# A change to a kernel

A Trainium2 kernel in raw Bass. Each change is traced through the code before it is run; then its result is given, and at the end why.

## The inputs

From the reference program:

~~~python
kernel_name = 'mk_perceiver_d1_seqx_r2_0f4abe'
~~~

The reference program's inputs, by name, type and shape:

~~~text
x: float32 [16, 64, 512]
ctx_1024: float32 [16, 512, 512]
L0_xattn_Wq: float32 [512, 512]
L0_xattn_bq: float32 [512]
L0_xattn_Wk: float32 [512, 512]
L0_xattn_bk: float32 [512]
L0_xattn_Wv: float32 [512, 512]
L0_xattn_bv: float32 [512]
L0_attn_x_proj_w: float32 [1024, 512]
L0_attn_dt_proj_w: float32 [1024, 512]
L0_attn_dt_proj_b: float32 [1024]
L0_attn_A_log: float32 [1024, 16]
L0_attn_D: float32 [1024]
L0_attn_B_proj_w: float32 [16, 512]
L0_attn_C_proj_w: float32 [16, 512]
L0_attn_conv_w: float32 [1024, 1, 4]
L0_attn_conv_b: float32 [1024]
L0_attn_out_proj_w: float32 [512, 1024]
L0_ffn_gate_weight: float32 [16, 512]
L0_ffn_e_bias: float32 [16]
L0_ffn_gate_proj: float32 [16, 256, 512]
L0_ffn_up_proj: float32 [16, 256, 512]
L0_ffn_down_proj: float32 [16, 512, 256]
~~~

## The kernel

This version passes the check below. Parts that the changes do not touch are left out, as marked.

~~~python
from contextlib import ExitStack
import concourse.bass as bass
from concourse import mybir
# ... lines 4 to 9 stand in the diff
DC = D // P
T = 64
NB = 16
S_CTX = 512
KEYS = S_CTX // 2
KC = KEYS // P
G = 4
GB = NB // G
# ... lines 18 to 27 stand in the diff
Q = H * TI
QB = Q // P
DI = 1024
NBK = DI // P
NS = 16
SW = NBK * GT
TAPS = 4
E = 16
TOPK = 4
# ... lines 37 to 42 stand in the diff
C_BV = C_BQ + DC
C_DTB = C_BV + DC
C_CW = C_DTB + NBK
C_CB = C_CW + NBK * TAPS
C_D = C_CB + NBK
C_A = C_D + NBK
C_BK = C_A + NBK * NS
C_EB = C_BK + DC * H
C_T4 = C_EB + E
# ... lines 52 to 131 stand in the diff
        sw_in = sem("small_w_in")
        wq_in = sem("wq_in")
        wk_in = sem("wk_in")
        wv_in = sem("wv_in")
        ctxT_in = [sem(f"ctx_t_in{s}") for s in range(2)]
        ctxN_in = [sem(f"ctx_n_in{s}") for s in range(2)]
# ... lines 138 to 144 stand in the diff
        act_step = sem("act_step")
        dve_step = sem("dve_step")
        aexp = sem("a_exp")
# ... lines 148 to 151 left out
        nrm_rdy = sem("norm_ready")
        a_full = sem("bankA_full")
        a_free = sem("bankA_free")
        d_full = sem("bankD_full")
        d_free = sem("bankD_free")
# ... lines 157 to 167 left out
        sp_rdy = sem("softplus_ready")
        tanh_rdy = sem("tanh_ready")
        dl_rdy = sem("delta_ready")
# ... lines 171 to 190 stand in the diff
            return NORM_A + n // NU * GROUP_A + DC + DC * DC + 2 * (n % NU + 1)
        block = es.enter_context(nc.Block())
        @block.sync
        def _(sp):
            def load_ctx_t(n):
                if n < G * NU:
                    if n >= 2:
                        sp.wait_ge(s_full, n - 1)
                    sp.dma_start(ctxT[n % 2], ctx_t[n // 2, n % 2].rearrange("(c p) k -> p c k", p=P))\
                      .then_inc(ctxT_in[n % 2], 16)
            def load_ctx_n(n):
                if n < G * NU:
# ... lines 203 to 205 left out
                    sp.dma_start(ctxN[n % 2], rows[n % 2]).then_inc(ctxN_in[n % 2], 16)
            def load_proj(g):
                sp.wait_ge(x1_rdy, g + 1)
                sp.dma_start(xp, xp_t.rearrange("(c p) n -> p c n", p=P)).then_inc(xpw_in, 16)
                sp.dma_start(dtw, dt_t.rearrange("(c p) n -> p c n", p=P)).then_inc(dtw_in, 16)
            def store_bc(g):
                sp.wait_ge(bc_rdy, g + 1)
                sp.dma_start(bc_dram[g], bcT).then_inc(bc_out, 16)
                sp.wait_ge(bc_out, 16 * (g + 1))
            def load_bc(k):
                if k >= 2:
# ... lines 217 to 236 stand in the diff
            sp.dma_start(wq, wq_t.rearrange("(c p) e -> p c e", p=P)).then_inc(wq_in, 16)
            sp.dma_start(wkt, wk.rearrange("(c p) e -> p c e", p=P)).then_inc(wk_in, 16)
            load_ctx_t(0)
            load_ctx_t(1)
            load_ctx_n(0)
            sp.dma_start(wv, wv_t.rearrange("(c p) e -> p c e", p=P)).then_inc(wv_in, 16)
            sp.dma_start(xs[:, NT:, :], x_v[:, NT:, :]).then_inc(xr_in, 16)
            sp.dma_start(bcw, bc_t.rearrange("(c p) e -> p c e", p=P)).then_inc(sw_in, 16)
            sp.dma_start(gwt, gate_t.rearrange("(c p) e -> p c e", p=P)).then_inc(sw_in, 16)
            sp.dma_start(ow, ow_t.rearrange("(k p) d -> p k d", p=P)).then_inc(ow_in, 16)
# ... lines 247 to 253 left out
            for g in range(G - 1):
                for s in range(LEAD):
                    load_bc(g * NS + s + 2)
                for k in range(NU):
# ... lines 258 to 260 left out
                    load_bc(g * NS + LEAD + k + 2)
                load_proj(g + 1)
                for s in range(LEAD + NU + 2, NS):
                    load_bc(g * NS + s)
# ... lines 265 to 280 stand in the diff
            ja, jd, norms = Count(), Count(), Count()
            def job_a():
                if ja.n >= 2:
                    pe.wait_ge(a_free, ja.n - 1)
                ja.n += 1
                return bank[6 + (ja.n - 1) % 2]
            def job_d():
                if jd.n >= 2:
                    pe.wait_ge(d_free, jd.n - 1)
                jd.n += 1
                return bank[4 + (jd.n - 1) % 2]
# ... lines 292 to 300 stand in the diff
                    mm.then_inc(a_full, 1)
            def attn_prep(g):
                if g == 0:
                    pe.wait_ge(wq_in, 16)
                pe.wait_ge(a_free, ja.n)
                for m in range(DC):
                    b = job_a()
                    for c in range(DC):
                        mm = pe.matmul(b[:, 0:GT], wq[:, c, m * P:(m + 1) * P], xT[:, c, :],
                                       start=(c == 0), stop=(c == DC - 1))
                    mm.then_inc(a_full, 1)
                pe.wait_ge(a_free, ja.n)
                b = job_d()
                for m in range(DC):
                    mm = pe.matmul(b[0:H, 0:GT], par[:, C_BK + m * H:C_BK + (m + 1) * H], qT[:, m, :],
# ... lines 316 to 366 left out
            def attention(g):
# ... lines 368 to 388 left out
                for t in range(NT):
                    b = job_d()
                    for m in range(DC):
                        mm = pe.transpose(b[:, m * P:(m + 1) * P], qT[:, m, t * P:(t + 1) * P], ident)
                    mm.then_inc(d_full, 1)
            def projections(g):
# ... lines 395 to 398 left out
                for c in range(DC):
                    mm = pe.matmul(b[0:2 * NS, 0:GT], bcw[:, c, :], xT[:, c, :], start=(c == 0), stop=(c == DC - 1))
                mm.then_inc(a_full, 1)
                for w, landed in ((xp, xpw_in), (dtw, dtw_in)):
                    pe.wait_ge(landed, 16 * (g + 1))
                    for k in range(0, NBK, 2):
                        b = job_a()
                        for kk in range(2):
                            for c in range(DC):
                                mm = pe.matmul(b[:, kk * GT:(kk + 1) * GT], w[:, c, (k + kk) * P:(k + kk + 1) * P],
                                               xT[:, c, :], start=(c == 0), stop=(c == DC - 1))
                        mm.then_inc(a_full, 1)
# ... lines 411 to 418 stand in the diff
                    for k in range(NBK):
# ... lines 420 to 466 stand in the diff
            attention(0)
            norm_transposes(0, NT, 2)
            projections(0)
            norm_transposes(NT, NT, 0)
            for g in range(G - 1):
                attention(g + 1)
                norm_transposes(0, NT, 2 if g + 2 < G else 1)
                projections(g + 1)
# ... lines 475 to 485 stand in the diff
            def step(ins):
                chain.n += 1
                ins.then_inc(act_step, 1)
                act.wait_ge(act_step, chain.n)
            def job_a():
                ja.n += 1
                act.wait_ge(a_full, ja.n)
                return bank[6 + (ja.n - 1) % 2]
            def norm_std(n):
                norms.n += 1
                act.wait_ge(var_rdy, norms.n)
# ... lines 497 to 503 stand in the diff
                for m in range(DC):
                    b = job_a()
                    o = qT[:, m, :].rearrange("p (b two i) -> p b i two", two=2, i=TI)
                    act.activation(o, b[:, 0:GT].rearrange("p (b i two) -> p b i two", two=2, i=TI), ACT.Identity,
                                   bias=par[:, C_BQ + m:C_BQ + m + 1], scale=DH ** -0.5).then_inc(a_free, 1)
# ... lines 509 to 580 left out
            def scan_decay(g, j, first=0, end=NBK):
                n = g * NS + j
                if j == 0 and first == 0:
                    act.wait_ge(dl_rdy, g + 1)
                if n >= 2 and first == 0:
                    act.wait_ge(scan_rd, n - 1)
                for k in range(first, end):
                    c = C_A + k * NS + j
                    ins = act.activation(dA[n % 2][:, k * GT:(k + 1) * GT], dlt[g % 2][:, k, :], ACT.Exp,
                                         scale=par[:, c:c + 1])
                if end == NBK:
                    ins.then_inc(da_rdy, 1)
            def attention_units(g):
                for k in range(NU):
                    n = g * NU + k
                    exps(n)
                    if g > 0:
                        scan_decay(g - 1, LEAD + k + 2, 0, NBK // 2)
                    normalise(n)
                    if k >= 1:
                        keep_ctx(k - 1)
                    if g > 0:
# ... lines 603 to 618 stand in the diff
                norm_copy(xT, NT)
                proj_bc(g)
                for k in range(0, NBK, 2):
# ... lines 622 to 641 left out
            for g in range(G - 1):
                scan_decay(g, 0)
                scan_decay(g, 1)
                attn_prep(g + 1)
                attention_units(g + 1)
                attn_end()
# ... lines 648 to 663 stand in the diff
            def step(ins):
                chain.n += 1
                ins.then_inc(dve_step, 1)
                dve.wait_ge(dve_step, chain.n)
            def job_d():
                jd.n += 1
                dve.wait_ge(d_full, jd.n)
                return bank[4 + (jd.n - 1) % 2]
            def norm(tile0, n, slot):
                tiles = [xs[:, tile0 + t, :] for t in range(n)]
                for t in range(n):
                    step(dve.bn_stats(st_[:, 6 * t:6 * t + 6], tiles[t]))
                for t in range(n):
                    ins = dve.bn_aggr(mv[:, t, :], st_[:, 6 * t:6 * t + 6])
                norms.n += 1
                ins.then_inc(var_rdy, 1)
                dve.wait_ge(std_rdy, norms.n)
                step(dve.reciprocal(rstd[:, 0:n], rstd[:, 0:n]))
                for t in range(n):
                    ins = dve.tensor_scalar(nrm[:, slot + t, :], tiles[t], mv[:, t, 0:1], rstd[:, t:t + 1],
                                            ALU.subtract, ALU.mult)
                ins.then_inc(nrm_rdy, 1)
                dve.wait_ge(nrm_rdy, norms.n)
# ... lines 687 to 699 left out
            def add_tiles(g):
                for t in range(NT):
                    b = job_d()
                    tile = xs[:, g * NT + t, :]
                    dve.tensor_tensor(tile, tile, b[:, :], ALU.add).then_inc(d_free, 1)
                dve.wait_ge(d_free, jd.n)
# ... lines 706 to 730 left out
            def y_start(g):
                for k in range(NBK):
                    ins = dve.tensor_scalar(acc[:, k, :], th_tmp[:, k * GT:(k + 1) * GT], par[:, C_D + k:C_D + k + 1],
                                            0.5, ALU.mult, ALU.mult)
                step(ins)
                first = dlt[g % 2].rearrange("p k (b t) -> p (k b) t", t=T)[:, :, 0:1]
                dve.memset(first, RESET).then_inc(dl_rdy, 1)
                dve.wait_ge(dl_rdy, g + 1)
            def invert_sums(n):
# ... lines 740 to 787 stand in the diff
                dve.tensor_tensor(m[2], x0, x1, ALU.add)
                step(dve.tensor_tensor(m[3], x2, x3, ALU.add))
                step(dve.tensor_tensor(m[0], m[0], m[1], ALU.add))
                step(dve.tensor_tensor(m[2], m[2], m[3], ALU.max))
# ... lines 792 to 835 stand in the diff
                ins = dve.memset(xi[s][:, :, 0:TAPS - 1], 0.0)
            ins.then_inc(pad_rdy, 1)
            dve.wait_ge(par_in, 16)
            step(dve.tensor_scalar(par[:, C_BQ:C_BQ + DC], par[:, C_BQ:C_BQ + DC], DH ** -0.5, None, ALU.mult))
# ... lines 840 to 856 left out
            for g in range(G - 1):
# ... lines 858 to 867 left out
                dve.nop().then_inc(x1_rdy, 1)
# ... lines 869 to 871 left out
                for k in range(0, NBK, 2):
                    if LEAD + NU + 1 + k // 2 < NS:
                        scan_step(g, LEAD + NU + 1 + k // 2)
                    conv(g + 1, k)
# ... lines 876 to 886 stand in the diff
    from concourse.bass_utils import run_bass_kernel_spmd
    a = {k: np.asarray(v) for k, v in inputs.items()}
    def cols(v, n):
# ... lines 890 to 894 left out
    tie = [np.broadcast_to(np.tril(np.ones((n, n), np.float32), -1).reshape(1, -1), (P, n * n)) for n in (NG, E)]
# ... lines 896 to 900 left out
    ctx = a["ctx_1024"]
# ... lines 902 to 915 left out
    for name, v in data.items():
        v = np.ascontiguousarray(v)
        arrays[f"in_{name}"] = v
        args.append(nc.dram_tensor(f"in_{name}", v.shape, F32, kind="ExternalInput").ap())
    args.append(nc.dram_tensor("bc_scratch", (G, 2 * NS, GT), F32, kind="Internal").ap())
    args.append(nc.dram_tensor("out_0", (G * GT, D), F32, kind="ExternalOutput").ap())
# ... lines 922 to 924 left out
~~~

## The check

Each version is built for the chip and then run in the instruction-level simulator with its race detector on. The run must end, and the outputs must be finite and agree with the reference within bounds. A version can fail by a data race, a semaphore race, a deadlock, NaN or inf, wrong values, a read of memory that it has not written, or a refusal by the build. The simulator fills memory that was never written with NaN and refuses most reads of bytes that still belong to an earlier tile.

## Change 1, to the kernel above

~~~diff
--- before.py
+++ after.py
@@ -4,6 +4,7 @@
 ALU = mybir.AluOpType
 ACT = mybir.ActivationFunctionType
 F32 = mybir.dt.float32
+F32R = mybir.dt.float32r
 AX_X = mybir.AxisListType.X
 P = 128
 D = 512
@@ -18,10 +19,6 @@
 GT = GB * T
 NT = GT // P
 NU = 2 * GB
-HALVES = 2
-HG = G // HALVES
-HT = HG * GT
-HNT = HT // P
 TI = T // 2
 H = 8
 DH = D // H
@@ -37,6 +34,13 @@
 I = 256
 IC = I // P
 NG = 4
+PIECES = 3
+CA = G - 1
+JA = E * CA
+JOBS = JA + E
+SCAN_JOBS = 40
+OUT_JOB = SCAN_JOBS + 2
+BK_PER_NORM = 512 // (NT * P)
 EPS = 1e-5
 RESET = 1e30
 C_BQ = 0
@@ -52,80 +56,107 @@
 C_T16 = C_T4 + NG * NG
 C_ID = C_T16 + E * E
 C_END = C_ID + P
+def job(j):
+    return (j // CA, j // CA, j % CA) if j < JA else (E + j - JA, j - JA, G - 1)
+def first_job(c):
+    return c if c < CA else JA
+def x_item(j):
+    return j + 2 * min(j + 1, CA) + (2 if j >= JA else 0)
+def y_item(j):
+    return j + (1 if j >= OUT_JOB else 0)
+def split_at(k):
+    f = CA * k if k < E else JA + k - E
+    if k == 0:
+        return (-1, -1, -1)
+    if k <= E:
+        return (max(f - 4, -1), f - 3, f - 2)
+    return (f - 2, f - 2, f - 1)
+SPLITS = {}
+for _k in range(2 * E):
+    for _p, _j in enumerate(split_at(_k)):
+        SPLITS.setdefault(_j, []).append((_k, _p))
+SCAN_PARTS = 4
+def scan_parts(j):
+    return [(q // SCAN_PARTS, q % SCAN_PARTS) for q in range(NS * SCAN_PARTS)
+            if q * SCAN_JOBS // (NS * SCAN_PARTS) == j]
 def perceiver_block(nc, x, ctx_t, ctx_n, wq_t, wk, wv_t, xp_t, dt_t, bc_t, ow_t, gate_t,
                     eg_t, eu_t, ed_t, params, bc_dram, out):
     with ExitStack() as es:
-        def sb(name, cols):
-            return es.enter_context(nc.sbuf_tensor(name, [P, cols], F32))
+        def sb(name, cols, dtype=F32, stack=es):
+            return stack.enter_context(nc.sbuf_tensor(name, [P, cols], dtype))
         def sem(name):
             return es.enter_context(nc.semaphore(name))
         xs_ = sb("x_tokens", G * NT * D)
         xs = xs_[:, :].rearrange("p (n d) -> p n d", d=D)
-        nrm_ = sb("normed", HNT * D)
+        nrm_ = sb("normed", 2 * NT * D)
         nrm = nrm_[:, :].rearrange("p (n d) -> p n d", d=D)
         sb8 = nrm_[0:H, 0:NU * Q].rearrange("p (u h i) -> p u h i", u=NU, h=H)
         bcT = nrm_[0:2 * NS, 0:GT]
-        lg, sc, sfc, gs = (nrm_[:, 1024 + k * HNT * E:1024 + (k + 1) * HNT * E] for k in range(4))
-        comb_ = sb("comb", HNT * E)
+        comb_ = sb("comb", G * NT * E)
         xT_ = sb("normed_t", DC * GT)
         xT = xT_[:, :].rearrange("p (c t) -> p c t", c=DC)
-        qT_ = sb("q_t", DC * GT)
-        qT = qT_[:, :].rearrange("p (m t) -> p m t", m=DC)
-        QT_ = sb("queries_ctx", NU * DC * Q)
-        QT = QT_[:, :].rearrange("p (u c q) -> p u c q", u=NU, c=DC)
-        dtw = QT_[:, 0:4096].rearrange("p (c n) -> p c n", c=DC)
-        xp = QT_[:, 4096:8192].rearrange("p (c n) -> p c n", c=DC)
-        sp_tmp = QT_[:, 0:SW]
-        th_tmp = QT_[:, SW:2 * SW]
-        MW = 2 * DC * I + IC * D
-        eg = [QT_[:, s * MW:s * MW + 1024].rearrange("p (c i) -> p c i", c=DC) for s in range(2)]
-        eu = [QT_[:, s * MW + 1024:s * MW + 2048].rearrange("p (c i) -> p c i", c=DC) for s in range(2)]
-        ed = [QT_[:, s * MW + 2048:s * MW + 3072].rearrange("p (c d) -> p c d", c=IC) for s in range(2)]
-        ctx_ = sb("ctx", 2 * (DC * KEYS + KC * D))
-        ctxT = [ctx_[:, s * 2048:s * 2048 + 1024].rearrange("p (c k) -> p c k", c=DC) for s in range(2)]
-        ctxN = [ctx_[:, s * 2048 + 1024:s * 2048 + 2048].rearrange("p (j d) -> p j d", j=KC) for s in range(2)]
         ow_ = sb("out_w", NBK * D)
         ow = ow_[:, :].rearrange("p (k d) -> p k d", k=NBK)
-        pp_ = sb("probs", 4 * QB * KEYS)
-        prob = [pp_[:, s * 512:(s + 1) * 512].rearrange("p (b k) -> p b k", b=QB) for s in range(2)]
-        probT = [pp_[:, 1024 + s * 512:1536 + s * 512].rearrange("p (j q) -> p j q", j=KC) for s in range(2)]
-        rk1 = pp_[:, 0:1024]
-        rk2 = pp_[:, 1024:2048]
-        w_ = sb("attn_weights", 3 * DC * D)
-        wq, wkt, wv = (w_[:, k * 2048:(k + 1) * 2048].rearrange("p (c d) -> p c d", c=DC) for k in range(3))
-        xTm = w_[:, 0:2048].rearrange("p (c t) -> p c t", c=DC)
-        th = [w_[:, 2048 + s * 512:2560 + s * 512] for s in range(2)]
-        hc = [w_[:, 3072 + s * 1024:4096 + s * 1024].rearrange("p (i t) -> p i t", i=IC) for s in range(2)]
         dA_ = sb("decay", 2 * SW)
         dA = [dA_[:, s * SW:(s + 1) * SW] for s in range(2)]
         hs_ = sb("state", SW)
         acc_ = sb("y_acc", SW)
-        del_ = sb("delta", 2 * SW)
-        u_ = sb("u", 2 * SW)
         acc = acc_[:, :].rearrange("p (k t) -> p k t", k=NBK)
-        del_s = [del_[:, s * SW:(s + 1) * SW] for s in range(2)]
-        u_s = [u_[:, s * SW:(s + 1) * SW] for s in range(2)]
-        dlt, u = ([a.rearrange("p (k t) -> p k t", k=NBK) for a in v] for v in (del_s, u_s))
+        del_1 = sb("delta_odd", SW)
+        u_1 = sb("u_odd", SW)
         bcs_ = sb("bc_bcast", 4 * GT)
         bcs = [bcs_[:, s * 2 * GT:(s + 1) * 2 * GT].rearrange("p (w t) -> p w t", w=2) for s in range(2)]
-        XP = GB * (T + TAPS - 1)
-        xi_ = sb("conv_in", 2 * 2 * XP)
-        xi = [xi_[:, s * 2 * XP:(s + 1) * 2 * XP].rearrange("p (k t) -> p k t", t=T + TAPS - 1) for s in range(2)]
         par = sb("params", C_END)
-        bcw_ = sb("bc_weights", DC * 2 * NS)
-        bcw = bcw_[:, :].rearrange("p (c n) -> p c n", c=DC)
         gwt_ = sb("gate_weights", DC * E)
         gwt = gwt_[:, :].rearrange("p (c n) -> p c n", c=DC)
         ident = par[:, C_ID:C_ID + P]
-        st_ = sb("stats", 6 * HNT)
-        mv_ = sb("mean_var", 2 * HNT)
+        st_ = sb("stats", 6 * NT)
+        mv_ = sb("mean_var", 2 * NT)
         mv = mv_[:, :].rearrange("p (n k) -> p n k", k=2)
-        rstd = sb("rstd", HNT)
+        rstd = sb("rstd", NT)
         nmax = sb("neg_max", 2 * QB)
         rsum = sb("row_sum", 2 * QB)
         ones8 = sb("ones", 1)
         epsc = sb("eps", 1)
+        with ExitStack() as early:
+            ctx_ = sb("ctx", 2 * (DC * KEYS + KC * D), stack=early)
+            ctxT = [ctx_[:, s * 2048:s * 2048 + 1024].rearrange("p (c k) -> p c k", c=DC) for s in range(2)]
+            ctxN = [ctx_[:, s * 2048 + 1024:s * 2048 + 2048].rearrange("p (j d) -> p j d", j=KC) for s in range(2)]
+            w_ = sb("attn_weights", 3 * DC * D, stack=early)
+            wq, wkt, wv = (w_[:, k * 2048:(k + 1) * 2048].rearrange("p (c d) -> p c d", c=DC) for k in range(3))
+            pp_ = sb("probs", 4 * QB * KEYS, stack=early)
+            prob = [pp_[:, s * 512:(s + 1) * 512].rearrange("p (b k) -> p b k", b=QB) for s in range(2)]
+            probT = [pp_[:, 1024 + s * 512:1536 + s * 512].rearrange("p (j q) -> p j q", j=KC) for s in range(2)]
+            qT_ = sb("q_t", DC * GT, stack=early)
+            qT = qT_[:, :].rearrange("p (m t) -> p m t", m=DC)
+            del_0 = sb("delta_even", SW, stack=early)
+            u_0 = sb("u_even", SW, stack=early)
+            XP = GB * (T + TAPS - 1)
+            xi_ = sb("conv_in", 2 * 2 * XP, stack=early)
+            xi = [xi_[:, s * 2 * XP:(s + 1) * 2 * XP].rearrange("p (k t) -> p k t", t=T + TAPS - 1) for s in range(2)]
+            bcw_ = sb("bc_weights", DC * 2 * NS, stack=early)
+            bcw = bcw_[:, :].rearrange("p (c n) -> p c n", c=DC)
+            QT_ = sb("queries_ctx", NU * DC * Q, stack=early)
+            QT = QT_[:, :].rearrange("p (u c q) -> p u c q", u=NU, c=DC)
+            dtw = QT_[:, 0:4096].rearrange("p (c n) -> p c n", c=DC)
+            xp = QT_[:, 4096:8192].rearrange("p (c n) -> p c n", c=DC)
+            sp_tmp = QT_[:, 0:SW]
+            th_tmp = QT_[:, SW:2 * SW]
+        del_s = [del_0[:, :], del_1[:, :]]
+        u_s = [u_0[:, :], u_1[:, :]]
+        dlt, u = ([a.rearrange("p (k t) -> p k t", k=NBK) for a in v] for v in (del_s, u_s))
+        raw = [sb(f"raw_w{p}", 1024)[:, :] for p in range(PIECES)]
+        w_hi, w_lo = ([[sb(f"w_{n}{p}_{s}", 1024, F32R)[:, :].rearrange("p (c i) -> p c i", c=IC if p == 2 else DC)
+                        for s in range(2)] for p in range(PIECES)] for n in ("hi", "lo"))
+        xm_hi, xm_lo = ([sb(f"x_{n}_{s}", DC * GT, F32R)[:, :] for s in range(CA)] for n in ("hi", "lo"))
+        h_hi, h_lo = ([sb(f"hidden_{n}_{s}", IC * GT, F32R)[:, :] for s in range(2)] for n in ("hi", "lo"))
+        th = [sb(f"tanh_{s}", IC * GT)[:, :] for s in range(2)]
+        hid = [sb(f"hidden_{s}", IC * GT)[:, :] for s in range(2)]
+        lg, sc, sfc, gs = (sb(f"route_{n}", NT * E)[:, :] for n in ("rank", "score", "choice", "group"))
+        rk1, rk2 = (nrm_[:, k * 512:(k + 1) * 512] for k in range(2))
         bank = [es.enter_context(nc.psum_tensor(f"bank{i}", [P, 512], F32)) for i in range(8)]
+        X = [(bank[0], bank[1]), (bank[2], bank[3])]
+        Y = [(bank[4], bank[5]), (bank[6], bank[7])]
         par_in = sem("params_in")
         x_in = sem("x_in")
         xr_in = sem("x_rest_in")
@@ -138,7 +169,7 @@
         dtw_in = sem("dt_w_in")
         xpw_in = sem("xp_w_in")
         ow_in = sem("out_w_in")
-        ew_in = [sem(f"expert_w_in{s}") for s in range(2)]
+        raw_in = [sem(f"raw_w_in{p}") for p in range(PIECES)]
         bc_in = [sem(f"bc_in{s}") for s in range(2)]
         bc_out = sem("bc_written")
         out_done = sem("out_done")
@@ -171,20 +202,26 @@
         da_rdy = sem("decay_ready")
         scan_rd = sem("decay_read")
         step_done = sem("scan_step_done")
-        gu_full = sem("gate_up_full")
+        w_hi_rdy = [sem(f"w_hi_ready{p}") for p in range(PIECES)]
+        w_rdy = [sem(f"w_split{p}") for p in range(PIECES)]
+        xt_rdy = sem("experts_x_t_ready")
+        xm_rdy = sem("experts_x_split")
+        lg_rdy = sem("logits_ready")
+        x_full = sem("x_pair_full")
+        x_free = sem("x_pair_free")
         th_rdy = sem("tanh_gate_ready")
-        h_rdy = sem("hidden_ready")
-        y_full = sem("y_full")
-        y_free = sem("y_free")
+        o_rdy = sem("hidden_ready")
+        h_hi_rdy = sem("hidden_hi_ready")
+        h_rdy = sem("hidden_split")
+        y_full = sem("y_pair_full")
+        y_free = sem("y_pair_free")
         out_rdy = sem("out_ready")
         LEAD = 5
-        NORM_A = DC * NT // HNT
+        NORM_A = DC // BK_PER_NORM
         ATTN_A = DC + DC * DC + 2 * NU + DC
         PROJ_A = 1 + NBK
         GROUP_A = 2 * NORM_A + ATTN_A + PROJ_A
         CONV_JOBS = [NORM_A + ATTN_A + NORM_A + 1 + g * GROUP_A for g in range(G)]
-        last = CONV_JOBS[G - 1] + NBK
-        ROUTE_JOBS = [last + (DC + 1) * (h + 1) for h in range(HALVES)]
         class Count:
             n = 0
         def ctx_read(n):
@@ -217,20 +254,19 @@
                     sp.wait_ge(step_done, k - 1)
                 src = bc_dram[k // NS].rearrange("(w s) t -> s w t", w=2)[k % NS]
                 sp.dma_start(bcs[k % 2], src.unsqueeze(0).to_broadcast([P, 2, GT])).then_inc(bc_in[k % 2], 16)
-            def load_expert(k):
-                if k < HALVES * E:
-                    e = k % E
-                    if k < 2:
+            def load_raw(k, p):
+                if k < 2 * E:
+                    if k == 0:
                         sp.wait_ge(dl_rdy, G)
                     else:
-                        sp.wait_ge(y_full, HNT * (k - 1))
-                    sp.dma_start(eg[k % 2], eg_t[e].rearrange("(c p) i -> p c i", p=P)).then_inc(ew_in[k % 2], 16)
-                    sp.dma_start(eu[k % 2], eu_t[e].rearrange("(c p) i -> p c i", p=P)).then_inc(ew_in[k % 2], 16)
-                    sp.dma_start(ed[k % 2], ed_t[e].rearrange("(c p) d -> p c d", p=P)).then_inc(ew_in[k % 2], 16)
-            def store_out(h):
-                sp.wait_ge(out_rdy, h + 1)
-                sp.dma_start(out[h * HT:(h + 1) * HT].rearrange("(n p) d -> p n d", p=P),
-                             xs[:, h * HNT:(h + 1) * HNT, :]).then_inc(out_done, 16)
+                        sp.wait_ge(w_rdy[p], k)
+                    w = (eg_t, eu_t, ed_t)[p][k % E]
+                    sp.dma_start(raw[p].rearrange("p (c i) -> p c i", c=IC if p == 2 else DC),
+                                 w.rearrange("(c p) i -> p c i", p=P)).then_inc(raw_in[p], 16)
+            def store_out(first, end, ready):
+                sp.wait_ge(out_rdy, ready)
+                sp.dma_start(out[first * P:end * P].rearrange("(n p) d -> p n d", p=P), xs[:, first:end, :])\
+                  .then_inc(out_done, 16)
             sp.dma_start(par[:, :], params).then_inc(par_in, 16)
             x_v = x.rearrange("(n p) d -> p n d", p=P)
             sp.dma_start(xs[:, 0:NT, :], x_v[:, 0:NT, :]).then_inc(x_in, 16)
@@ -265,16 +301,16 @@
                 store_bc(g + 1)
                 load_bc((g + 1) * NS)
                 load_bc((g + 1) * NS + 1)
-            load_expert(0)
-            load_expert(1)
-            for e in range(E):
-                load_expert(e + 2)
-                if e + 2 < NS:
-                    load_bc((G - 1) * NS + e + 2)
-            store_out(0)
-            for e in range(E):
-                load_expert(E + e + 2)
-            store_out(1)
+            for p in range(PIECES):
+                load_raw(0, p)
+            for j in range(-1, JOBS):
+                for k, p in SPLITS.get(j, []):
+                    load_raw(k + 1, p)
+                for state, part in scan_parts(j):
+                    if part == SCAN_PARTS - 1 and state + 2 < NS:
+                        load_bc((G - 1) * NS + state + 2)
+            store_out(0, CA * NT, 1)
+            store_out(CA * NT, G * NT, 2)
             sp.wait_ge(out_done, 32)
         @block.tensor
         def _(pe):
@@ -292,9 +328,9 @@
             def norm_transposes(first, n, new):
                 norms.n += new
                 pe.wait_ge(nrm_rdy, norms.n)
-                for c0 in range(0, DC, HNT // n):
+                for c0 in range(0, DC, BK_PER_NORM):
                     b = job_a()
-                    for c in range(HNT // n):
+                    for c in range(BK_PER_NORM):
                         for t in range(n):
                             mm = pe.transpose(b[:, (c * n + t) * P:(c * n + t + 1) * P],
                                               nrm[:, first + t, (c0 + c) * P:(c0 + c + 1) * P], ident)
@@ -411,8 +447,6 @@
             def out_proj(g):
                 if g == 0:
                     pe.wait_ge(ow_in, 16)
-                if g == G - 1:
-                    pe.wait_ge(y_free, HNT * E)
                 pe.wait_ge(step_done, NS * (g + 1))
                 for t in range(NT):
                     b = job_d()
@@ -420,47 +454,66 @@
                         mm = pe.matmul(b[:, :], acc[:, k, t * P:(t + 1) * P], ow[:, k, :],
                                        start=(k == 0), stop=(k == NBK - 1))
                     mm.then_inc(d_full, 1)
-            def route():
-                norm_transposes(0, HNT, 1)
-                pe.wait_ge(a_free, ja.n)
-                b = job_a()
-                for t in range(HNT):
-                    for c in range(DC):
-                        mm = pe.matmul(b[:, t * E:(t + 1) * E], xTm[:, c, t * P:(t + 1) * P], gwt[:, c, :],
-                                       start=(c == 0), stop=(c == DC - 1))
-                mm.then_inc(a_full, 1)
-            def gate_up(n):
-                k, i = n // IC, n % IC
-                if i == 0:
-                    pe.wait_ge(ew_in[k % 2], 48 * (k // 2 + 1))
+            def x_pair(n):
                 if n >= 2:
-                    pe.wait_ge(h_rdy, n - 1)
-                for w, o in ((eg, 0), (eu, 1)):
-                    for c in range(DC):
-                        mm = pe.matmul(bank[2 * (n % 2) + o][:, :], w[k % 2][:, c, i * P:(i + 1) * P], xTm[:, c, :],
-                                       start=(c == 0), stop=(c == DC - 1))
-                mm.then_inc(gu_full, 1)
-            def down(k):
-                pe.wait_ge(h_rdy, IC * (k + 1))
-                if k % E > 0:
-                    pe.wait_ge(y_free, HNT * k)
-                else:
-                    pe.wait_ge(d_free, jd.n)
-                    pe.wait_ge(a_free, ja.n)
-                for t in range(HNT):
+                    pe.wait_ge(x_free, n - 1)
+                return X[n % 2]
+            def prepare(c):
+                n = x_item(first_job(c)) - 2
+                b = x_pair(n)
+                norms.n += 1
+                pe.wait_ge(nrm_rdy, norms.n)
+                for k in range(DC):
+                    for t in range(NT):
+                        o = (k % BK_PER_NORM * NT + t) * P
+                        mm = pe.transpose(b[k // BK_PER_NORM][:, o:o + P], nrm[:, c % 2 * NT + t, k * P:(k + 1) * P], ident)
+                mm.then_inc(x_full, 1)
+                b = x_pair(n + 1)
+                pe.wait_ge(xt_rdy, c + 1)
+                for t in range(NT):
+                    for k in range(DC):
+                        mm = pe.matmul(b[0][:, t * E:(t + 1) * E], xT[:, k, t * P:(t + 1) * P], gwt[:, k, :],
+                                       start=(k == 0), stop=(k == DC - 1))
+                mm.then_inc(x_full, 1)
+            def split_matmul(o, w, x, chunks):
+                terms = [(a, b, k) for a, b in ((0, 0), (0, 1), (1, 0)) for k in range(chunks)]
+                for q, (a, b, k) in enumerate(terms):
+                    mm = pe.matmul(o, w[a](k), x[b](k), start=(q == 0), stop=(q == len(terms) - 1))
+                return mm
+            def gate_up(j):
+                k, e, c = job(j)
+                b = x_pair(x_item(j))
+                if first_job(c) == j:
+                    pe.wait_ge(xm_rdy, c + 1)
+                xm = [(lambda q, v=v: v[c % CA][:, q * GT:(q + 1) * GT]) for v in (xm_hi, xm_lo)]
+                for p in range(2):
+                    pe.wait_ge(w_rdy[p], k + 1)
                     for i in range(IC):
-                        mm = pe.matmul(bank[4 + t][:, :], hc[k % 2][:, i, t * P:(t + 1) * P], ed[k % 2][:, i, :],
-                                       start=(i == 0), stop=(i == IC - 1))
-                    mm.then_inc(y_full, 1)
-            def experts(h):
-                gate_up(h * E * IC)
-                gate_up(h * E * IC + 1)
-                for k in range(h * E, (h + 1) * E):
-                    if (k + 1) % E:
-                        gate_up(IC * (k + 1))
-                    down(k)
-                    if (k + 1) % E:
-                        gate_up(IC * (k + 1) + 1)
+                        w = [(lambda q, v=v: v[p][k % 2][:, q, i * P:(i + 1) * P]) for v in (w_hi, w_lo)]
+                        mm = split_matmul(b[p][:, i * GT:(i + 1) * GT], w, xm, DC)
+                mm.then_inc(x_full, 1)
+            def y_pair(n):
+                if n >= 2:
+                    pe.wait_ge(y_free, n - 1)
+                return Y[n % 2]
+            def down(j):
+                k, e, c = job(j)
+                b = y_pair(y_item(j))
+                pe.wait_ge(w_rdy[2], k + 1)
+                pe.wait_ge(h_rdy, j + 1)
+                for t in range(NT):
+                    hp = [(lambda q, v=v: v[j % 2][:, q * GT + t * P:q * GT + (t + 1) * P]) for v in (h_hi, h_lo)]
+                    w = [(lambda q, v=v: v[2][k % 2][:, q, :]) for v in (w_hi, w_lo)]
+                    mm = split_matmul(b[t][:, :], hp, w, IC)
+                mm.then_inc(y_full, 1)
+            def last_out_proj():
+                b = y_pair(y_item(OUT_JOB) - 1)
+                pe.wait_ge(step_done, NS * G)
+                for t in range(NT):
+                    for k in range(NBK):
+                        mm = pe.matmul(b[t][:, :], acc[:, k, t * P:(t + 1) * P], ow[:, k, :],
+                                       start=(k == 0), stop=(k == NBK - 1))
+                mm.then_inc(y_full, 1)
             pe.wait_ge(par_in, 16)
             pe.wait_ge(ones_rdy, 1)
             norm_transposes(0, NT, 1)
@@ -475,11 +528,17 @@
                 if g + 2 < G:
                     norm_transposes(NT, NT, 0)
                 out_proj(g)
-            route()
-            experts(0)
-            out_proj(G - 1)
-            route()
-            experts(1)
+            pe.wait_ge(d_free, jd.n)
+            pe.wait_ge(a_free, ja.n)
+            for j in range(-2, JOBS):
+                if j + 2 < JOBS:
+                    if first_job(job(j + 2)[2]) == j + 2:
+                        prepare(job(j + 2)[2])
+                    gate_up(j + 2)
+                if j == OUT_JOB:
+                    last_out_proj()
+                if j >= 0:
+                    down(j)
         @block.scalar
         def _(act):
             ja, chain, norms = Count(), Count(), Count()
@@ -497,7 +556,7 @@
                 act.activation(rstd[:, 0:n], mv[:, 0:n, 1], ACT.Sqrt, bias=epsc[:, 0:1]).then_inc(std_rdy, 1)
             def norm_copy(dst, n):
                 flat = dst.rearrange("p c t -> p (c t)")
-                for c in range(DC * n // HNT):
+                for c in range(DC // BK_PER_NORM):
                     b = job_a()
                     act.activation(flat[:, c * 512:(c + 1) * 512], b[:, :], ACT.Copy).then_inc(a_free, 1)
             def attn_prep(g):
@@ -603,16 +662,37 @@
                         scan_decay(g - 1, LEAD + k + 2, NBK // 2)
                     copy_probs(n)
                 keep_ctx(NU - 1)
-            def gate_tanh(n):
-                act.wait_ge(gu_full, n + 1)
-                if n >= 2:
-                    act.wait_ge(h_rdy, n - 1)
-                act.activation(th[n % 2], bank[2 * (n % 2)][:, :], ACT.Tanh, scale=0.5).then_inc(th_rdy, 1)
-            def route():
-                norm_std(HNT)
-                norm_copy(xTm, HNT)
-                b = job_a()
-                act.activation(lg, b[:, 0:HNT * E], ACT.Exp, scale=-1.0).then_inc(a_free, 1)
+            def split_hi(k, p):
+                act.wait_ge(raw_in[p], 16 * (k + 1))
+                if k >= 2:
+                    last = CA * (k - 1) - 1 if k - 2 < E else JA + k - 2 - E
+                    if p < 2:
+                        act.wait_ge(x_full, x_item(last) + 1)
+                    else:
+                        act.wait_ge(y_full, y_item(last) + 1)
+                act.activation(w_hi[p][k % 2].rearrange("p c i -> p (c i)"), raw[p], ACT.Copy).then_inc(w_hi_rdy[p], 1)
+            def prepare(c):
+                n = x_item(first_job(c)) - 2
+                act.wait_ge(x_full, n + 1)
+                for k in range(2):
+                    ins = act.activation(xT_[:, k * 512:(k + 1) * 512], X[n % 2][k][:, :], ACT.Copy)
+                    ins = act.activation(xm_hi[c % CA][:, k * 512:(k + 1) * 512], X[n % 2][k][:, :], ACT.Copy)
+                ins.then_inc(xt_rdy, 1)
+                if c + 1 < CA:
+                    norm_std(NT)
+                act.wait_ge(x_full, n + 2)
+                act.activation(lg, X[(n + 1) % 2][0][:, 0:NT * E], ACT.Exp, scale=-1.0).then_inc(lg_rdy, 1)
+            def gate_tanh(j):
+                n = x_item(j)
+                act.wait_ge(x_full, n + 1)
+                if j >= 2:
+                    act.wait_ge(o_rdy, j - 1)
+                act.activation(th[j % 2], X[n % 2][0][:, :], ACT.Tanh, scale=0.5).then_inc(th_rdy, 1)
+            def hidden_hi(j):
+                act.wait_ge(o_rdy, j + 1)
+                if j >= 2:
+                    act.wait_ge(y_full, y_item(j - 2) + 1)
+                act.activation(h_hi[j % 2], hid[j % 2], ACT.Copy).then_inc(h_hi_rdy, 1)
             def projections(g):
                 late = list(range(LEAD + NU + 2, NS)) if g > 0 else []
                 norm_std(NT)
@@ -648,16 +728,28 @@
                 if g + 2 < G:
                     norm_std(NT)
                 projections(g + 1)
-            route()
             scan_decay(G - 1, 0)
             scan_decay(G - 1, 1)
-            for n in range(E * IC):
-                gate_tanh(n)
-                if n % IC == 1 and n // IC + 2 < NS:
-                    scan_decay(G - 1, n // IC + 2)
-            route()
-            for n in range(E * IC, 2 * E * IC):
-                gate_tanh(n)
+            act.wait_ge(dl_rdy, G)
+            norm_std(NT)
+            for j in range(-1, JOBS):
+                if j + 1 < JOBS and first_job(job(j + 1)[2]) == j + 1:
+                    prepare(job(j + 1)[2])
+                early = [kp for kp in SPLITS.get(j, []) if kp[1] < 2 or kp[0] <= E]
+                for k, p in early:
+                    split_hi(k, p)
+                if j + 1 < JOBS:
+                    gate_tanh(j + 1)
+                if j == OUT_JOB + 1:
+                    norm_std(NT)
+                if j >= 0:
+                    hidden_hi(j)
+                for k, p in SPLITS.get(j, []):
+                    if (k, p) not in early:
+                        split_hi(k, p)
+                for state, part in scan_parts(j):
+                    if part == 1 and state + 2 < NS:
+                        scan_decay(G - 1, state + 2)
         @block.vector
         def _(dve):
             jd, chain, norms = Count(), Count(), Count()
@@ -740,48 +832,63 @@
                 dve.wait_ge(p_exp, n + 1)
                 rs = rsum[:, n % 2 * QB:(n % 2 + 1) * QB]
                 dve.reciprocal(rs, rs).then_inc(sum_rdy, 1)
-            def scan_step(g, j, unit=None):
+            def scan_step(g, j, unit=None, parts=range(SCAN_PARTS)):
                 n = g * NS + j
                 h = hs_[:, :]
                 h3 = h.rearrange("p (k t) -> p k t", k=NBK)
                 bs, cs = (bcs[n % 2][:, w, :].unsqueeze(1).to_broadcast([P, NBK, GT]) for w in range(2))
-                dve.wait_ge(bc_in[n % 2], 16 * (n // 2 + 1))
-                step(dve.tensor_tensor(h3, u[g % 2], bs, ALU.mult))
+                if 0 in parts:
+                    dve.wait_ge(bc_in[n % 2], 16 * (n // 2 + 1))
+                    step(dve.tensor_tensor(h3, u[g % 2], bs, ALU.mult))
                 if unit is not None:
                     invert_sums(unit)
-                dve.wait_ge(da_rdy, n + 1)
-                dve.tensor_tensor_scan(h, dA[n % 2], h, 0.0, ALU.mult, ALU.add).then_inc(scan_rd, 1)
-                dve.wait_ge(scan_rd, n + 1)
-                step(dve.tensor_tensor(h3, h3, cs, ALU.mult))
-                dve.tensor_tensor(acc_[:, :], acc_[:, :], h, ALU.add).then_inc(step_done, 1)
-                dve.wait_ge(step_done, n + 1)
+                if 1 in parts:
+                    dve.wait_ge(da_rdy, n + 1)
+                    dve.tensor_tensor_scan(h, dA[n % 2], h, 0.0, ALU.mult, ALU.add).then_inc(scan_rd, 1)
+                    dve.wait_ge(scan_rd, n + 1)
+                if 2 in parts:
+                    step(dve.tensor_tensor(h3, h3, cs, ALU.mult))
+                if 3 in parts:
+                    dve.tensor_tensor(acc_[:, :], acc_[:, :], h, ALU.add).then_inc(step_done, 1)
+                    dve.wait_ge(step_done, n + 1)
             def rank(out, v, n, tie):
-                gt = rk1[:, 0:HNT * n * n].rearrange("p (t i j) -> p t i j", t=HNT, i=n)
-                eq = rk2[:, 0:HNT * n * n].rearrange("p (t i j) -> p t i j", t=HNT, i=n)
-                for t in range(HNT):
+                gt = rk1[:, 0:NT * n * n].rearrange("p (t i j) -> p t i j", t=NT, i=n)
+                eq = rk2[:, 0:NT * n * n].rearrange("p (t i j) -> p t i j", t=NT, i=n)
+                for t in range(NT):
                     mine = v[:, t, :].unsqueeze(2).to_broadcast([P, n, n])
                     other = v[:, t, :].unsqueeze(1).to_broadcast([P, n, n])
                     dve.tensor_tensor(gt[:, t], other, mine, ALU.is_gt)
                     ins = dve.tensor_tensor(eq[:, t], other, mine, ALU.is_equal)
                 step(ins)
-                ties = tie.unsqueeze(1).to_broadcast([P, HNT, n * n])
-                flat = [r[:, 0:HNT * n * n].rearrange("p (t q) -> p t q", t=HNT) for r in (rk1, rk2)]
+                ties = tie.unsqueeze(1).to_broadcast([P, NT, n * n])
+                flat = [r[:, 0:NT * n * n].rearrange("p (t q) -> p t q", t=NT) for r in (rk1, rk2)]
                 step(dve.tensor_tensor(flat[1], flat[1], ties, ALU.mult))
                 step(dve.tensor_tensor(flat[0], flat[0], flat[1], ALU.add))
-                step(dve.tensor_reduce(out, rk1[:, 0:HNT * n * n].rearrange("p (r j) -> p r j", j=n), AX_X, ALU.add))
-            def route(h):
-                if h == 0:
+                step(dve.tensor_reduce(out, rk1[:, 0:NT * n * n].rearrange("p (r j) -> p r j", j=n), AX_X, ALU.add))
+            def prepare_norm(c):
+                if c == 0:
                     dve.wait_ge(bc_out, 16 * G)
-                norm(h * HNT, HNT, 0)
-                dve.wait_ge(a_free, ROUTE_JOBS[h])
+                norm(c * NT, NT, c % 2 * NT)
+            def prepare_input(c):
+                n = x_item(first_job(c)) - 2
+                dve.wait_ge(xt_rdy, c + 1)
+                for k in range(2):
+                    v = slice(k * 512, (k + 1) * 512)
+                    ins = dve.tensor_tensor(xm_lo[c % CA][:, v], X[n % 2][k][:, :], xm_hi[c % CA][:, v], ALU.subtract)
+                ins.then_inc(x_free, 1)
+                dve.wait_ge(x_free, n + 1)
+                dve.nop().then_inc(xm_rdy, 1)
+            def route(c):
+                dve.wait_ge(lg_rdy, c + 1)
+                dve.nop().then_inc(x_free, 1)
                 tie4, tie16 = par[:, C_T4:C_T4 + NG * NG], par[:, C_T16:C_T16 + E * E]
-                eb = par[:, C_EB:C_EB + E].unsqueeze(1).to_broadcast([P, HNT, E])
+                eb = par[:, C_EB:C_EB + E].unsqueeze(1).to_broadcast([P, NT, E])
                 step(dve.tensor_scalar(sc, lg, 1.0, None, ALU.add))
                 step(dve.reciprocal(sc, sc))
-                tiles = lambda v: v.rearrange("p (t e) -> p t e", t=HNT)
+                tiles = lambda v: v.rearrange("p (t e) -> p t e", t=NT)
                 step(dve.tensor_tensor(tiles(sfc), tiles(sc), eb, ALU.add))
                 f = sfc.rearrange("p (r k) -> p r k", k=E // NG)
-                m = [gs[:, k * HNT * NG:(k + 1) * HNT * NG] for k in range(4)]
+                m = [gs[:, k * NT * NG:(k + 1) * NT * NG] for k in range(4)]
                 x0, x1, x2, x3 = (f[:, :, k] for k in range(4))
                 dve.tensor_tensor(m[0], x0, x1, ALU.max)
                 dve.tensor_tensor(m[1], x2, x3, ALU.max)
@@ -792,44 +899,50 @@
                 step(dve.tensor_tensor(m[0], m[0], m[2], ALU.max))
                 rank(m[1], tiles(m[0]), NG, tie4)
                 step(dve.tensor_scalar(m[1], m[1], 2.0, None, ALU.is_lt))
-                step(dve.tensor_tensor(f, f, m[1].unsqueeze(2).to_broadcast([P, HNT * NG, E // NG]), ALU.mult))
+                step(dve.tensor_tensor(f, f, m[1].unsqueeze(2).to_broadcast([P, NT * NG, E // NG]), ALU.mult))
                 rank(lg, tiles(sfc), E, tie16)
                 step(dve.tensor_scalar(lg, lg, float(TOPK), None, ALU.is_lt))
                 step(dve.tensor_tensor(sc, sc, lg, ALU.mult))
-                den = gs[:, 0:HNT]
+                den = gs[:, 0:NT]
                 step(dve.tensor_reduce(den, tiles(sc), AX_X, ALU.add))
                 step(dve.tensor_scalar(den, den, 1e-20, None, ALU.add))
                 step(dve.reciprocal(den, den))
                 step(dve.tensor_scalar(den, den, 0.5, None, ALU.mult))
-                step(dve.tensor_tensor(tiles(comb_[:, :]), tiles(sc), den.unsqueeze(2).to_broadcast([P, HNT, E]), ALU.mult))
-            def hidden(n):
-                k, i = n // IC, n % IC
-                dve.wait_ge(th_rdy, n + 1)
-                if i == 0 and k >= 2:
-                    dve.wait_ge(y_full, HNT * (k - 1))
-                o = hc[k % 2][:, i, :]
-                step(dve.scalar_tensor_tensor(out=o, in0=th[n % 2], scalar=1.0, in1=bank[2 * (n % 2)][:, :],
-                                              op0=ALU.add, op1=ALU.mult))
-                dve.tensor_tensor(o, o, bank[2 * (n % 2) + 1][:, :], ALU.mult).then_inc(h_rdy, 1)
-            def add_expert(k):
-                for t in range(HNT):
-                    tile = xs[:, (k // E) * HNT + t, :]
-                    dve.wait_ge(y_full, HNT * k + t + 1)
-                    dve.scalar_tensor_tensor(out=tile, in0=bank[4 + t][:, :], scalar=comb_[:, t * E + k % E:t * E + k % E + 1],
-                                             in1=tile, op0=ALU.mult, op1=ALU.add).then_inc(y_free, 1)
-                dve.wait_ge(y_free, HNT * (k + 1))
-            def experts(h):
-                hidden(h * E * IC)
-                hidden(h * E * IC + 1)
-                for k in range(h * E, (h + 1) * E):
-                    if h == 0:
-                        scan_step(G - 1, k)
-                    if (k + 1) % E:
-                        hidden(IC * (k + 1))
-                    add_expert(k)
-                    if (k + 1) % E:
-                        hidden(IC * (k + 1) + 1)
-                dve.nop().then_inc(out_rdy, 1)
+                step(dve.tensor_tensor(tiles(comb_[:, c * NT * E:(c + 1) * NT * E]), tiles(sc), den.unsqueeze(2).to_broadcast([P, NT, E]), ALU.mult))
+            def split_lo(k, p):
+                dve.wait_ge(w_hi_rdy[p], k + 1)
+                flat = [v[p][k % 2].rearrange("p c i -> p (c i)") for v in (w_hi, w_lo)]
+                dve.tensor_tensor(flat[1], raw[p], flat[0], ALU.subtract).then_inc(w_rdy[p], 1)
+            def hidden(j):
+                b = X[x_item(j) % 2]
+                dve.wait_ge(th_rdy, j + 1)
+                o = hid[j % 2]
+                step(dve.scalar_tensor_tensor(out=o, in0=th[j % 2], scalar=1.0, in1=b[0][:, :], op0=ALU.add, op1=ALU.mult))
+                dve.tensor_tensor(o, o, b[1][:, :], ALU.mult).then_inc(x_free, 1)
+                dve.wait_ge(x_free, x_item(j) + 1)
+                dve.nop().then_inc(o_rdy, 1)
+            def hidden_lo(j):
+                dve.wait_ge(h_hi_rdy, j + 1)
+                dve.tensor_tensor(h_lo[j % 2], hid[j % 2], h_hi[j % 2], ALU.subtract).then_inc(h_rdy, 1)
+            def add_expert(j):
+                k, e, c = job(j)
+                n = y_item(j)
+                dve.wait_ge(y_full, n + 1)
+                for t in range(NT):
+                    tile = xs[:, c * NT + t, :]
+                    w = (c * NT + t) * E + e
+                    ins = dve.scalar_tensor_tensor(out=tile, in0=Y[n % 2][t][:, :], scalar=comb_[:, w:w + 1],
+                                                   in1=tile, op0=ALU.mult, op1=ALU.add)
+                ins.then_inc(y_free, 1)
+                dve.wait_ge(y_free, n + 1)
+            def add_last_scan():
+                n = y_item(OUT_JOB) - 1
+                dve.wait_ge(y_full, n + 1)
+                for t in range(NT):
+                    tile = xs[:, CA * NT + t, :]
+                    ins = dve.tensor_tensor(tile, tile, Y[n % 2][t][:, :], ALU.add)
+                ins.then_inc(y_free, 1)
+                dve.wait_ge(y_free, n + 1)
             dve.memset(epsc[:, :], EPS)
             dve.memset(ones8[:, :], 1.0).then_inc(ones_rdy, 1)
             for s in range(2):
@@ -876,11 +989,38 @@
                 scan_inputs(g + 1)
                 add_tiles(g)
                 y_start(g + 1)
-            route(0)
-            experts(0)
-            add_tiles(G - 1)
-            route(1)
-            experts(1)
+            prepare_norm(0)
+            for j in range(-1, JOBS):
+                if j + 1 < JOBS and first_job(job(j + 1)[2]) == j + 1:
+                    c = job(j + 1)[2]
+                    prepare_input(c)
+                    if c + 1 < CA:
+                        prepare_norm(c + 1)
+                    route(c)
+                early = [kp for kp in SPLITS.get(j, []) if kp[1] < 2 or kp[0] <= E]
+                for k, p in early:
+                    split_lo(k, p)
+                if j + 1 < JOBS:
+                    hidden(j + 1)
+                parts = scan_parts(j)
+                for state, part in parts[:1]:
+                    scan_step(G - 1, state, parts=(part,))
+                if j - 1 == OUT_JOB:
+                    add_last_scan()
+                    prepare_norm(G - 1)
+                if j >= 1:
+                    add_expert(j - 1)
+                if j - 1 == JA - 1:
+                    dve.nop().then_inc(out_rdy, 1)
+                if j >= 0:
+                    hidden_lo(j)
+                for k, p in SPLITS.get(j, []):
+                    if (k, p) not in early:
+                        split_lo(k, p)
+                for state, part in parts[1:]:
+                    scan_step(G - 1, state, parts=(part,))
+            add_expert(JOBS - 1)
+            dve.nop().then_inc(out_rdy, 1)
 def kernel(**inputs):
     import numpy as np
     import concourse.bacc as bacc
~~~

### Trace

1. Hunks in order.
- Constants: `F32R`; half constants removed; `PIECES=3`, `CA=3`, `JA=48`, `JOBS=64`, `OUT_JOB=42`, `BK_PER_NORM=2`; `job`, `x_item`, `y_item`, `SPLITS`, `scan_parts`.
- SBUF: attention tensors, `del_0`, `u_0` move to stack `early`. Later tensors are `raw`, `w_hi/lo`, `xm_hi/lo`, `h_hi/lo`, `th`, `hid`, `lg/sc/sfc/gs`. `rk1`, `rk2` move into `nrm_`. `X` is banks 0-3, `Y` banks 4-7.
- Semaphores: `raw_in`, `w_hi_rdy`, `w_rdy`, `xt_rdy`, `xm_rdy`, `lg_rdy`, `x_full/free`, `o_rdy`, `h_hi_rdy`; `NORM_A` restated.
- SP: `load_raw`, `store_out`, new tail loop.
- PE: `norm_transposes` bounds; the `y_free` wait leaves `out_proj`; `prepare`, `split_matmul`, `gate_up`, `down`, `last_out_proj`, new loop.
- ACT: `norm_copy` bound; `split_hi`, `prepare`, `gate_tanh`, `hidden_hi`, new loop.
- DVE: `scan_step` in parts, `rank` on `NT`, `prepare_norm`, `prepare_input`, `route`, `split_lo`, `hidden`, `hidden_lo`, `add_expert`, `add_last_scan`, new loop.

2. Constants. `GT=256`, `NT=2`, `NU=8`, `DC=4`, `SW=2048`. Old `NORM_A` was 4·2/4 = 2, and the new one is 4/2 = 2. The `norm_transposes` step was `HNT // n` = 2 and is still 2. `norm_copy` runs 2 trips as before.

3. Space, in 4-byte elements per partition.
- Persistent: 4096+2048+128+1024+4096+4096+4·2048+1024+640+64+28 = 25436.
- Early: 4096+6144+2048+1024+2048+2048+1072+128+8192 = 26800.
- Peak: 52236·4 = 208944 bytes, against about 212992 usable by the Trainium skill, "SBUF — State Buffer". The margin is 4048 bytes before alignment of 29 tensors.
- Late set: 3072+12288+6144+2048+1024+1024+128 = 25728, which fits in the freed 26800.

4. Do late tensors overwrite early ones still in use?
- SP's first raw load has `sp.wait_ge(dl_rdy, G)`, and ACT has `act.wait_ge(dl_rdy, G)`.
- DVE ends `y_start(3)` with `dve.wait_ge(dl_rdy, g + 1)`. That follows the stepped read of `th_tmp` and `add_tiles(2)`.
- `add_tiles(2)` follows `out_proj(2)`, which waits `step_done >= 48`, so group 2 has finished with `del_0` and `u_0`.
- Group 3 has `g % 2 = 1` and uses the persistent `del_1`, `u_1`.
- Most of the last attention readers are in lines left out. The printed waits on `dl_rdy` close what is visible.

5. Operands. The `F32R` tensors are written by ACT Copy and DVE subtract into SBUF, and both operands of `split_matmul` are `F32R` with an fp32 PSUM output. Output widths are 256 and 512 columns, inside one bank. Each DVE instruction has at most one PSUM tensor input: `X[..][k]`, `b[0]`, `b[1]`, `Y[..][t]`. Whether the build accepts engine writes of `F32R` here, the Trainium skill does not say. This stays open as a possibility only.

6. X items. `x_item(0)=2`, `x_item(1)=5`, `x_item(2)=8`, `x_item(3)=9`. So `prepare(0)` uses items 0 and 1, `prepare(1)` items 3 and 4, `prepare(2)` items 6 and 7. `x_free` rises as follows: `prepare_input(0)` 1, `route(0)` 2, `hidden(0)` 3, `prepare_input(1)` 4, `route(1)` 5, `hidden(1)` 6. Item n waits for `x_free >= n - 1`, which is the release of item n-2. For chunk 3, `x_item(48)` = 48+6+2 = 56 and `x_item(47)` = 53, leaving items 54 and 55 for `prepare(3)`. The counts agree.

7. Does trip j = -1 make progress?
- `SPLITS[-1]` = (0,0), (0,1), (0,2), (1,0).
- DVE `prepare_norm(0)` pairs with ACT's `norm_std(NT)` before the loop. PE transposes, ACT copies and raises `xt_rdy` to 1.
- ACT's inner `norm_std` needs `var_rdy` from `prepare_norm(1)`, which follows `prepare_input(0)`, which needs only `xt_rdy >= 1`.
- PE logits raise `x_full` to 2, and ACT raises `lg_rdy` to 1.
- `split_hi(1,0)` needs `raw_in[0] >= 32`. That load needs `w_rdy[0] >= 1` from `split_lo(0,0)`, which follows `route(0)`, already released.
- No cycle forms on this trip.

8. `rk1`, `rk2`: `nrm_[:, k * 512:(k + 1) * 512]`. With `D=512` these are exactly `nrm` slots 0 and 1. `prepare_norm(c)` writes slots `c % 2 * NT` onward, so even chunks use slots 0 and 1. Can `rank` write them while PE still needs them?
- c = 0: `prepare_norm(1)` writes slots 2 and 3. `route(0)` waits `lg_rdy >= 1`, which follows `x_full >= 2` and so the transposes of slots 0 and 1. This case is ordered.
- c = 1, trip j = 0: the order is `prepare_input(1)`, `prepare_norm(2)`, `route(1)`. `norm(4, 2, 0)` writes slots 0 and 1 and raises `nrm_rdy`.
- `route(1)` then waits `lg_rdy >= 2` and runs `dve.nop().then_inc(x_free, 1)`, taking `x_free` to 5.
- PE `prepare(2)`, n = 6, waits `x_free >= 5` and `nrm_rdy`, then reads `nrm[:, 0 + t, k * P:(k + 1) * P]`. Before it stands `gate_up(1)`, which waits `x_free >= 4`, `xm_rdy >= 2`, `w_rdy[p] >= 1`, all raised before `route(1)`.
- After the nop DVE waits only on `dve_step`. `rank(m[1], ..., NG, tie4)` writes columns 0-31 of `rk1` and `rk2`, and `rank(lg, ..., E, tie16)` writes all 512 columns of both.
- The reads come after the nop on PE's side and the writes come after it on DVE's side. No semaphore links the two: `lg_rdy >= 2` covers the transposes of chunk 1 only.
- PE's reads of slots 0 and 1 for chunk 2 and DVE's `rank` writes to the same bytes are unordered on every schedule.

9. Remaining places.
- `lg` for chunk 1: ACT writes it after `norm_std` waits on `var_rdy` of `prepare_norm(2)`, which follows the stepped `route(0)`.
- `xT_` rewrite in ACT `prepare(1)` waits `x_full >= 4`, past the logits of item 1.
- `gs` holds 32 columns, four slices of 8. `comb_` holds 128, and the largest index is 7·16+15 = 127.
- `hid[j % 2]`: `hidden(j+1)` follows `hidden_lo(j-1)`, which waited `h_hi_rdy >= j`. `h_lo` is covered through `hidden_hi`'s `y_full` wait.
- `split_hi(2,0)`: `last` = 2, and it waits `x_full >= 9`, the completion of `gate_up(2)`, the last reader of that slot.
- Y items: `last_out_proj` takes item 42 and `down(42)` item 43. At DVE j = 43, `add_last_scan` comes before `add_expert(42)`. The removed `y_free` wait belonged to `out_proj(3)`, now replaced by `y_pair`.
- Scan: part 63 maps to 63·40//64 = 39, before `OUT_JOB`, so `step_done` reaches 64.
- Chunk 3 norms into slots 2 and 3, clear of `rk1` and `rk2`. `out_rdy` rises twice, matching the two stores.

10. Weighing. Step 8 is certain on every schedule and is met on the second trip of the expert loop, with no earlier fault found in the printed lines. A refusal over `F32R` or alignment padding (steps 3 and 5) would come first but is only possible. Were the race not flagged, chunk 2 would take rank data as input and give wrong values. The forecast is a data race between `rank` in `route(1)` and the transposes of `prepare(2)` on `nrm_[:, 0:1024]`.

Verdict before the run: it fails with a data race (chance of passing: 3 in 100).

### Result

The version failed with a data race.

~~~text
RaceCondition: Single-core race (core 0)
READ(normed) without proper synchronization with prior op WRITE(normed) which is DVE instruction #587, but this READ is only synchronized with DVE instructions through #576.
Prior Instruction I-10089 : DVE TensorTensor wait:S[dve_step]>=227 out=[dt.float32@normed_set:[[2048, 128], [1, 16]]] in=[dt.float32@route_group_set:[[32, 128], [0, 4], [1, 4]], dt.float32@route_group_set:[[32, 128], [1, 4], [0, 4]]] op=AluOpType.is_gt 
Current Instruction I-2604 :  PE Matmult wait:S[norm_ready]>=11 out=[dt.float32@bank0_set:[[512, 128], [1, 128]]] in=[dt.float32@params_set+512:[[640, 128], [1, 128]], dt.float32@normed_set:[[2048, 128], [1, 128]]] start_tensor_calc=True stop_tensor_calc=True is_transpose=True tile_size=(128, 128) tile_position=(0, 0) 
Prior Instruction Traceback:
  File 
~~~

## Trying a fix

Step 8 found this fault: the message's DVE `is_gt` write of `normed` is `rank` in `route(1)`, and the PE transpose waiting `norm_ready>=11` into `bank0` belongs to `prepare(2)`. `rank` needs scratch in the chunk's own, already transposed slots.

~~~diff
--- before.py
+++ after.py
@@ -154,5 +154,5 @@
         hid = [sb(f"hidden_{s}", IC * GT)[:, :] for s in range(2)]
         lg, sc, sfc, gs = (sb(f"route_{n}", NT * E)[:, :] for n in ("rank", "score", "choice", "group"))
-        rk1, rk2 = (nrm_[:, k * 512:(k + 1) * 512] for k in range(2))
+        rk = [[nrm_[:, (s * NT + k) * 512:(s * NT + k + 1) * 512] for k in range(2)] for s in range(2)]
         bank = [es.enter_context(nc.psum_tensor(f"bank{i}", [P, 512], F32)) for i in range(8)]
         X = [(bank[0], bank[1]), (bank[2], bank[3])]
@@ -852,5 +852,6 @@
                     dve.tensor_tensor(acc_[:, :], acc_[:, :], h, ALU.add).then_inc(step_done, 1)
                     dve.wait_ge(step_done, n + 1)
-            def rank(out, v, n, tie):
+            def rank(out, v, n, tie, c):
+                rk1, rk2 = rk[c % 2]
                 gt = rk1[:, 0:NT * n * n].rearrange("p (t i j) -> p t i j", t=NT, i=n)
                 eq = rk2[:, 0:NT * n * n].rearrange("p (t i j) -> p t i j", t=NT, i=n)
@@ -898,8 +899,8 @@
                 step(dve.tensor_tensor(m[2], m[2], m[3], ALU.max))
                 step(dve.tensor_tensor(m[0], m[0], m[2], ALU.max))
-                rank(m[1], tiles(m[0]), NG, tie4)
+                rank(m[1], tiles(m[0]), NG, tie4, c)
                 step(dve.tensor_scalar(m[1], m[1], 2.0, None, ALU.is_lt))
                 step(dve.tensor_tensor(f, f, m[1].unsqueeze(2).to_broadcast([P, NT * NG, E // NG]), ALU.mult))
-                rank(lg, tiles(sfc), E, tie16)
+                rank(lg, tiles(sfc), E, tie16, c)
                 step(dve.tensor_scalar(lg, lg, float(TOPK), None, ALU.is_lt))
                 step(dve.tensor_tensor(sc, sc, lg, ALU.mult))
~~~

`route(c)` now writes only slots `c % 2 * NT` and the next, whose transposes `lg_rdy >= c + 1` covers; the next norm sits in the other pair. Its later reuse follows `rank` in DVE order, behind the waits of its `step` calls. No count or space total changes. Recounting `x_free`, `y_free` and the split waits through chunk 3 shows no cycle. The remaining risk is a hidden fault in later jobs or the accuracy of the `F32R` split. Chance of passing: 86 in 100.

The patched version failed with a data race.

~~~text
RaceCondition: Single-core race (core 0)
WRITE(hidden_0) without proper synchronization with prior op READ(hidden_0) which is DVE instruction #665, but this WRITE is only synchronized with DVE instructions through #664.
Prior Instruction I-10243 : DVE TensorTensor wait:S[hidden_hi_ready]>=3 out=[dt.float32r@hidden_lo_0_set:[[512, 128], [1, 512]]] in=[dt.float32@hidden_0_set:[[512, 128], [1, 512]], dt.float32r@hidden_hi_0_set:[[512, 128], [1, 512]]] op=AluOpType.subtract  update:S[hidden_split]++1
[cut]
~~~

### A second try, on top of the first

The race on `normed` is gone; a fault that it hid now shows. The prior instruction, waiting `hidden_hi_ready>=3`, is `hidden_lo(2)`: DVE #665 reads `hidden_0`. The current instruction is cut, but the write is likely the first one of `hidden(4)`, since `hid[j % 2]` returns two jobs later. On DVE, `hidden_lo(2)` runs in trip 2 and `hidden(4)` in trip 3. `SPLITS` has no entry for 2 that is late, `prepare_input` and `route` are absent there, so the writer waits only on `th_rdy`. Only PE waits on `h_rdy`, the completion of the read. Change 1 brought both functions. DVE must wait for that increment before reusing the slot. A wait in `hidden_lo` covers every job; the other new DVE reads reach their next write through waited `x_free`, `y_free` or `w_rdy` chains.

~~~diff
--- before.py
+++ after.py
@@ -926,4 +926,5 @@
                 dve.wait_ge(h_hi_rdy, j + 1)
                 dve.tensor_tensor(h_lo[j % 2], hid[j % 2], h_hi[j % 2], ALU.subtract).then_inc(h_rdy, 1)
+                dve.wait_ge(h_rdy, j + 1)
             def add_expert(j):
                 k, e, c = job(j)
~~~

`hidden_lo(j)` raises `h_rdy` to `j + 1` itself, so the wait cannot block for good and holds before `hidden(j + 2)` writes the slot. No increment or space total changes, and PE's `h_rdy` waits stay right. Recounted reuse of `th`, `h_hi`, `h_lo`, the weight slots and the banks shows a chain for each. A further fault in the later jobs, or wrong `F32R` values, stays possible. Chance of passing: 80 in 100.

The patched version passed the check.

The run confirms both repairs together, though not on a chip: slot scratch ends the `normed` race, and the wait cures the `hidden_0` fault. The same wait for the count `j - 1`, placed before the write in `hidden(j)` from job 2 on, would do too. The runs do not show that a chip would meet the second fault, in which one engine reads and later writes the same bytes. Between the pair also runs `split_lo(2, 1)`, whose `w_hi_rdy` wait does not cover the read. For `h_hi` the reuse goes through `h_rdy` and `y_full` as well. Change 1 did not bring both functions: it added `hidden_lo` and rewrote `hidden`, which stood there before.

## Why change 1 failed

The deciding rule is from the code: scratch that aliases a slot of a buffer may be written only once the writing engine is ordered after that slot's reads, here by a wait that follows the reader's signal. Before the change `rk1` and `rk2` lay in `pp_`, apart from `nrm_`, so writes to them could not meet the transposes' reads.

The second rule is that of the check: a DVE write over bytes that an earlier DVE instruction reads needs a wait that covers the read, or an explicit drain. The old `hidden` wrote `hc`, which PE read, and `y_full` guarded its reuse. Jobs 0 and 1 escaped because a scan part with its own wait follows `hidden_lo` in trips 0 and 1; `scan_parts(2)` holds one part, which comes before it.

A chip could be harmed by the first fault too (not run). The Trainium skill, "Trainium Architecture — The Big Picture", says engines synchronise only through semaphores, so PE could transpose rank flags in place of chunk 2's normed tokens.

The trace in hindsight. Step 8 decided it for the first fault: it ran chunk 1 by hand and named the pair of accesses. Step 10 put the effect too strongly: chunk 2 takes rank data only where the writes of `rank` land before the transposes read, and the race leaves that open.

Step 9 cleared `hid[j % 2]` on an incomplete check. Its `h_hi_rdy` wait covers ACT's read only, not DVE's own read in `hidden_lo(j-1)` against the write in `hidden(j+1)`. The second run stopped there, and the patched version orders that pair with `dve.wait_ge(h_rdy, j + 1)`.

The runs settle the doubts of steps 3 and 5: the build accepted the SBUF total and the `F32R` writes, and the values of the patched version were within bounds. Step 4 rested partly on left-out attention lines.

To carry over. When scratch is carved out of a buffer whose slots alternate by chunk, run the odd and the even chunk by hand. Check that the scratch sits on the slot whose reader has signalled, not on the slot just filled for the next chunk. For every reused slot list all its readers, the writing engine's own included, and find the wait that covers each.
